# A change to a kernel

A Trainium2 kernel in raw Bass. Each change is traced through the code before it is run; then its result is given, and at the end why.

## The inputs

The reference program's inputs, by name, type and shape:

~~~text
L0_attn_u: float32 [4, 2048, 512]
L0_attn_a: float32 [512]
L0_attn_b: float32 [512]
L0_attn_c: float32 [512]
L0_attn_d: float32 [512]
L0_attn_gate_w: float32 [512, 512]
L0_attn_gate_b: float32 [512]
L0_attn_d_lr_u: float32 [512, 4]
L0_attn_d_lr_v: float32 [4, 512]
L0_ffn_gate_up_packed: int32 [2816, 64]
L0_ffn_gate_up_scales: float16 [4, 2816]
L0_ffn_down_packed: int32 [512, 176]
L0_ffn_down_scales: float16 [11, 512]
L0_c: float32 [4, 512]
L0_wmod: float32 [512, 3072]
~~~

## The kernel

This version passes the check below. Parts that the changes do not touch are left out, as marked.

~~~python
import numpy as np
import concourse.bass as bass
from concourse import mybir
from contextlib import ExitStack
F32 = mybir.dt.float32
F32R = mybir.dt.float32r
F16 = mybir.dt.float16
I32 = mybir.dt.int32
ALU = mybir.AluOpType
ACT = mybir.ActivationFunctionType
P = 128
def adaln_block_kernel(nc, u, a, b, c, d, gate_w, gate_b, d_lr_u, d_lr_v,
                       gu_packed, gu_scales, dn_packed, dn_scales, cond, wmod, out):
    NB, T, D = u.shape
    HID = gu_packed.shape[0] // 2
    RANK = d_lr_u.shape[1]
    NMOD = wmod.shape[1] // D
    TOK = 512
    NSUB = TOK // P
    TPB = T // TOK
    DC = D // P
    NCH = HID // P
    WPG = P // 8
# ... lines 24 to 27 left out
    xv = u.rearrange("b (j s p) d -> (b j) s p d", p=P, s=NSUB)
    ov = out.rearrange("b (j s p) d -> (b j) s p d", p=P, s=NSUB)
    ug_dram = nc.dram_tensor("ug_scratch", [NB * TPB, P, DC, TOK], F32).ap()
    xn_dram = nc.dram_tensor("xnew_scratch", [NB * TPB, NSUB, P, D], F32).ap()
    gb_dram = nc.dram_tensor("gb_scratch", [NB, D], F32).ap()
    with ExitStack() as ctx:
        def sb(name, shape, dt, scope=ctx):
            return scope.enter_context(nc.sbuf_tensor(name, shape, dt))
        def pb(name):
            return ctx.enter_context(nc.psum_tensor(name, [P, 512], F32))
        def sem(name):
# ... lines 39 to 47 stand in the diff
        ident = sb("ident", [P, P], F32)
        vec = sb("vec", [P, 5, DC], F32)
        modT = sb("modT", [P, NB, 5, DC], F32)
        modA = sb("modA", [P, 2, DC], F32)
# ... lines 52 to 59 left out
        stat = sb("stat", [P, 4, 6], F32)
        mvA = sb("mvA", [P, 2, 2], F32)
        mvP = sb("mvP", [P, 2, 2], F32)
        rsA = sb("rsA", [P, 2, 2], F32)
        rsP = sb("rsP", [P, 2, 2], F32)
        ssq = sb("ssq", [P, NSUB], F32)
        rms = sb("rms", [P, NSUB, 2], F32)
# ... lines 67 to 75 left out
        cT = sb("cT", [P, DC, NB], F32)
        crow, csig = xb[0:NB, 0, :], xb[0:NB, 1, :]
        with ExitStack() as early:
# ... lines 79 to 88 stand in the diff
        with ExitStack() as early:
            gpk = sb("gu_words", [P, 2 * NCH, D // 8], I32, early)
            dpk = sb("dn_words", [P, DC, HID // 8], I32, early)
            scl = sb("scales", [P, 2, 2 * HID], F16, early)
            raw = sb("raw", [P, 2, 512], F32, early)
            nib = sb("nib", [P, 2 * HID], I32, early)
            ident16 = sb("ident16", [P, P], F16, early)
        X1 = sb("ffn_x1", [P, DC, TOK], F32R)
# ... lines 97 to 106 stand in the diff
        ups = pb("up_ps")
        yps = [pb(f"y_ps{s}") for s in range(NSUB)]
        dq_banks = [ups] + yps[0:2]
        xT_banks = yps[2:4]
        NDQ = len(dq_banks)
        modps = gps
        S_ = {n: sem(n) for n in """
            cond_in vec_in lr_in gw_in gpk_in dpk_in ident_ok const_ok
            csig_ok silu_ok cT_mm cT_ok mod_mm mod_row modt_mm modt_ok mod_fix gb_saved
# ... lines 116 to 130 stand in the diff
        ug_in = sem("ug_in")
        xn_out = [sem(f"xn_out{i}") for i in range(2)]
        y_out = [sem(f"y_out{i}") for i in range(NSUB)]
        START = 1
        STARTED = {"dve": [S_[k] for k in ("gs_ok", "h_ok", "y_used")],
                   "pool": [S_[k] for k in ("out_ok", "h2_ok")],
# ... lines 137 to 151 stand in the diff
        for gi, (kind, c0, nc_) in enumerate(GROUPS):
            if kind == "gu":
                UNITS += [(gi, o, min(4, 2 * NCH - o), kind, c0, P * o) for o in range(0, 2 * NCH, 4)]
# ... lines 155 to 161 stand in the diff
            n_ = GROUPS[gi][2]
            v = nib[:, :].bitcast(F16)
            for i in range(nb_):
                blk = b0 + i if kind == "gu" else i * n_ + b0
                yield v[:, 2 * P * blk + 1:2 * P * (blk + 1):2]
        def dq_dst(uu, which):
            gi, b0, nb_, kind, ch, col = UNITS[uu]
            w = (W1, W2) if kind == "gu" else (V1, V2)
# ... lines 170 to 172 left out
        todo, unpacked = list(range(NU)), set()
        def some(n_, may_unpack=True):
            steps = []
            while todo and len(steps) < n_:
                first = todo[0] == 0 or UNITS[todo[0]][0] != UNITS[todo[0] - 1][0]
                if first and UNITS[todo[0]][0] not in unpacked:
                    if not may_unpack:
                        break
                    unpacked.add(UNITS[todo[0]][0])
                    steps.append(("unpack", UNITS[todo[0]][0]))
                elif todo[0] >= FIRST_UNDER_END and ("gate", TPB - 1, DC - 1) not in PROLOGUE:
# ... lines 184 to 215 left out
        def freed(eng, piece, m, r, bt):
            kind, s = piece
            if kind == "xT":
                eng.wait_ge(S_["hT_ok"], 4 * m + s + 1)
            elif kind == "gate":
                eng.wait_ge(S_["gate_sig"], 4 * m + s + 1)
            elif kind == "lr":
                eng.wait_ge(S_["lr_prod"], bt + 1)
            elif kind == "yT":
                eng.wait_ge(S_["x_new"], 4 * r + s + 1)
            else:
                eng.wait_ge(S_["x_next"], 4 * r + s + 1)
# ... lines 228 to 238 left out
        def bank_of(piece, j, with_a):
# ... lines 240 to 243 left out
        def _(sp):
            for first in STARTED["sp"]:
                sp.sem_inc(first, START)
            wmv = wmod.rearrange("(k p) (i d) -> i p k d", p=P, d=D)
# ... lines 248 to 251 left out
            def load_scales(gi):
# ... lines 253 to 257 left out
                else:
                    src, size = dn_scales[c0:c0 + n_, :].rearrange("g o -> (g o)").unsqueeze(0), n_ * D
                sp.dma_start(scl[:, gi % 2, 0:size], src.broadcast_to([P, size])).then_inc(scl_in[gi % 2], 16)
            def load_x_attn(m, s):
# ... lines 262 to 272 stand in the diff
            for s in range(NSUB):
                load_x_attn(0, s)
            sp.dma_start(gwr[:, :, :], gate_w.rearrange("(c p) d -> p c d", p=P)).then_inc(S_["gw_in"], 16)
# ... lines 276 to 279 left out
            with nc.allow_non_contiguous_dma(reason="small vectors by channel"):
                for i, v in enumerate((a, b, c, d, gate_b)):
                    sp.dma_start(vec[:, i, :], v.rearrange("(c p) -> p c", p=P)).then_inc(S_["vec_in"], 16)
                for c_ in range(DC):
                    sp.dma_start(lrv[:, c_, :], d_lr_v[:, P * c_:P * (c_ + 1)].rearrange("r p -> p r")
# ... lines 285 to 289 left out
            def store_ug(m, e):
                sp.wait_ge(S_["ug_done"], 4 * m + e + 1)
                sp.dma_start(ug_dram[m, :, e, :], ugo[:, e % 2, :]).then_inc(ug_out[e % 2], 16)
            def load_ug(r, m):
                if m is not None:
# ... lines 295 to 297 left out
                for k in range(2):
                    sp.wait_ge(ug_out[k], 32 * r + 32)
                sp.dma_start(chan[:, :, :], ug_dram[r, :, :, :]).then_inc(ug_in, 16)
            def load_x_prep(r, s, first):
                if s < 2:
                    if not first:
                        sp.wait_ge(S_["p_norm"], 4 * r)
                        sp.wait_ge(y_out[s], START + 16 * r - 16)
# ... lines 306 to 309 left out
                sp.dma_start(xb[:, s % 2, :], xv[r, s, :, :]).then_inc(xb_in[s % 2], 16)
# ... lines 311 to 313 left out
            def load_x_final(n, s, r):
# ... lines 315 to 319 left out
                else:
                    sp.wait_ge(y_out[s], START + 16 * n)
                    sp.wait_ge(xn_out[s % 2], 32 * n + 32)
                sp.dma_start(fin[s], xn_dram[n, s, :, :]).then_inc(fin_in[s], 16)
            def store_out(n, s):
                sp.wait_ge(S_["out_ok"], START + 4 * n + s + 1)
                sp.dma_start(ov[n, s, :, :], fin[s]).then_inc(y_out[s], 16)
# ... lines 327 to 334 left out
            for item in PROLOGUE:
                kind, q = item[0], item[1]
                if kind == "xT" and q < TPB - 1:
                    load_x_attn(q + 1, item[2])
                if kind == "mod" and q < NMOD - 1:
                    load_mod(q + 1)
                if kind == "modT" and q == 4:
                    sp.wait_ge(S_["mod_fix"], 2 * FIXES)
                    sp.dma_start(gb_dram, mrow[:, GB * D:(GB + 1) * D]).then_inc(S_["gb_saved"], 16)
# ... lines 344 to 352 left out
            for s in range(NSUB):
# ... lines 354 to 356 left out
            def step(n, j, with_a, with_p):
                m, r = n + TPB, n + 1
                if j == 0:
                    if not isinstance(n, int) or n > 0:
                        sp.wait_ge(S_["out_ok"], START + 4 * n)
                    sp.wait_ge(S_["dq_w2"], NU)
                    sp.wait_ge(S_["gb_saved"], 16)
                    bt = n // TPB if isinstance(n, int) else (n_batch[0])
# ... lines 365 to 384 stand in the diff
                for j in range(TPB):
                    step(TPB * bt + j, j, True, True)
            for j in range(TPB):
                step(TPB * (NB - 1) + j, j, False, j < TPB - 1)
            for s in range(NSUB):
                sp.wait_ge(y_out[s], START + 16 * NB * TPB)
            sp.wait_ge(S_["gb_saved"], 16)
            for k in range(2):
                sp.wait_ge(xn_out[k], 32 * NB * TPB)
                sp.wait_ge(ug_out[k], 32 * NB * TPB)
        @block.gpsimd
        def _(pool):
            for first in STARTED["pool"]:
                pool.sem_inc(first, START)
            nc.gpsimd.memset(ident[:, :], 0.0).then_inc(S_["const_ok"], 1)
# ... lines 400 to 403 left out
            nc.gpsimd.affine_select(out=ident[:, :], in_=ident[:, :], compare_op=ALU.not_equal, fill=1.0,
                                    base=0, pattern=[[-1, P]], channel_multiplier=1).then_inc(S_["ident_ok"], 1)
            pool.wait_ge(S_["ident_ok"], 1)
            nc.gpsimd.tensor_copy(ident16[:, :], ident[:, :]).then_inc(S_["ident_ok"], 1)
            def rstd(mv, rs, s, got, mid, done, idx):
                pool.wait_ge(S_[got], idx + 1)
                nc.gpsimd.tensor_tensor(rs[:, s % 2, 0:1], mv[:, s % 2, 1:2], k_eps[:, 0:1],
                                        ALU.add).then_inc(S_[mid], 1)
# ... lines 412 to 414 left out
            def rstd_a(m, s):
                rstd(mvA, rsA, s, "a_mv", "a_eps", "a_rstd", 4 * m + s)
            def rstd_p(r, s):
                rstd(mvP, rsP, s, "p_mv", "p_eps", "p_rstd", 4 * r + s)
            def final(n):
                for s in range(NSUB):
                    pool.wait_ge(S_["sq_ok"], START + 4 * n + s + 1)
                    nc.gpsimd.tensor_tensor(rms[:, s, 0:1], ssq[:, s:s + 1], k_eps[:, 1:2],
                                            ALU.add).then_inc(S_["rms_a"], 1)
                    pool.wait_ge(S_["rms_a"], 4 * n + s + 1)
                    nc.gpsimd.tensor_tensor(rms[:, s, 1:2], rms[:, s, 0:1], k_pow[:, :],
                                            ALU.pow).then_inc(S_["rms_ok"], 1)
            def dq_low(uu):
                pool.wait_ge(S_["dq_w1"], uu + 1)
                nc.gpsimd.tensor_tensor(dq_dst(uu, 1), raw[:, uu % 2, 0:P * UNITS[uu][2]], dq_dst(uu, 0).bitcast(F32),
                                        ALU.subtract).then_inc(S_["dq_w2"], 1)
# ... lines 431 to 437 stand in the diff
            for item in PROLOGUE:
                kind, q = item[0], item[1]
                if kind == "norm":
                    rstd_a(q, 2 * item[2])
                    rstd_a(q, 2 * item[2] + 1)
                if kind == "dq":
                    dq_low(q)
                if kind == "yT" and q:
# ... lines 446 to 469 stand in the diff
            for j in range(TPB):
                step(TPB * (NB - 1) + j, j, False, j < TPB - 1)
        @block.scalar
        def _(act):
            for first in STARTED["act"]:
                act.sem_inc(first, START)
            def batch_cols(dst, rows, bt, done):
                for i, row in enumerate(rows):
                    src = modT[:, bass.ds(bt, 1), row, :] if not isinstance(bt, int) else modT[:, bt:bt + 1, row, :]
                    ins = nc.scalar.activation(dst[:, i:i + 1, :], src, ACT.Copy)
                ins.then_inc(S_[done], 1)
                act.wait_ge(S_[done], bt + 1)
            def x_evac(m, s, j, first_piece_wait):
                if j == 0 and s == 0:
                    batch_cols(modA, (SA, CA), bt_of(m), "modA_ok")
                act.wait_ge(S_["xT_mm"], 4 * m + s + 1)
                if s == 0 and first_piece_wait is not None:
                    act.wait_ge(S_["x2_ok"], first_piece_wait)
                if s == 0 and early_tile(m) and m >= 2:
                    act.wait_ge(S_["ug_done"], 4 * m - 4)
                src = xT_banks[s % 2] if early_tile(m) else bank_of(("xT", s), j, True)
                for c_ in range(DC):
                    ins = nc.scalar.activation(hT_of(m)[:, c_, P * s:P * (s + 1)], src[:, P * c_:P * (c_ + 1)],
                                               ACT.Identity, bias=modA[:, 0, c_:c_ + 1], scale=modA[:, 1, c_:c_ + 1])
                ins.then_inc(S_["hT_ok"], 1)
            def gate_sig(m, e):
                act.wait_ge(S_["gate_mm"], 4 * m + e + 1)
                if e < 2:
# ... lines 498 to 500 left out
                    else:
                        act.wait_ge(y_out[2 + e], START + 16 * (m - TPB))
# ... lines 503 to 507 left out
            def h_evac(r, s, j_r, ffn_before):
# ... lines 509 to 512 left out
                for c_ in range(DC):
                    ins = nc.scalar.activation(chan[:, c_, P * s:P * (s + 1)], src[:, P * c_:P * (c_ + 1)],
                                               ACT.Identity, bias=modP[:, 0, c_:c_ + 1], scale=modP[:, 1, c_:c_ + 1])
                ins.then_inc(S_["x_next"], 1)
            def split_x(r, c_, ffn_before):
                if c_ == 0:
                    act.wait_ge(S_["x_next"], 4 * r + 4)
                    if ffn_before:
                        act.wait_ge(S_["u_mm"], NCH * r)
                nc.scalar.activation(X1[:, c_, :], chan[:, c_, :], ACT.Copy).then_inc(S_["x1_ok"], 1)
            def chunk_sig(n, i):
                q = NCH * n + i
                act.wait_ge(S_["g_mm"], q + 1)
                act.wait_ge(S_["h2_ok"], START + (q - 1 if i else q))
                if i == 1:
                    act.wait_ge(S_["sq_ok"], START + 4 * n)
                nc.scalar.activation(S[:, i % 2, :], gps[:, :], ACT.Sigmoid, scale=SHIFT_UP).then_inc(S_["sig_ok"], 1)
            def chunk_h1(n, i):
                q = NCH * n + i
                act.wait_ge(S_["h_ok"], START + q + 1)
                if i == 0:
                    act.wait_ge(S_["y_mm"], START + 4 * n)
                else:
                    act.wait_ge(S_["d_mm"], START + (NCH - 1) * n + i - 1)
                nc.scalar.activation(H1[:, i % 2, :], S[:, i % 2, :], ACT.Copy).then_inc(S_["h1_ok"], 1)
            def final(n):
                act.wait_ge(S_["h2_ok"], START + NCH * n + NCH - 1)
                for s in range(NSUB):
                    act.wait_ge(S_["y_mm"], START + 4 * n + s + 1)
                    if s:
                        act.wait_ge(S_["sq_ok"], START + 4 * n + s)
                    nc.scalar.activation(S[:, 1, :], yps[s][:, :], ACT.Square, scale=float(D) ** -0.5,
                                         accum_out=ssq[:, s:s + 1]).then_inc(S_["sq_ok"], 1)
# ... lines 546 to 551 left out
            nc.scalar.activation(cT[:, :, :], bank[0][:, 0:DC * NB].rearrange("p (c b) -> p c b", b=NB),
                                 ACT.Copy).then_inc(S_["cT_ok"], 1)
            def mod(t):
                i = MODS[t]
                act.wait_ge(S_["mod_mm"], t + 1)
                dst, src = mrow[:, D * i:D * (i + 1)], modps[0:NB, :]
                if i in (SB, CB):
                    dst = dst.rearrange("b (c j w) -> b c w j", j=8, w=WPG)
# ... lines 560 to 562 left out
            def mod_T(t):
                act.wait_ge(S_["modt_mm"], MOD_T.index(t) + 1)
                nc.scalar.activation(modT[:, :, MODS[t], :],
                                     modps[:, 0:DC * NB].rearrange("p (c b) -> p b c", b=NB),
                                     ACT.Copy).then_inc(S_["modt_ok"], 1)
            def dq(uu):
                if uu == GROUP_END[DC - 1] and uu < FIRST_UNDER_END:
                    act.wait_ge(S_["gb_saved"], 16)
                if uu == FIRST_UNDER_END:
                    act.wait_ge(S_["ug_done"], 4 * TPB)
                    act.wait_ge(S_["xT_mm"], 4 * TPB)
                act.wait_ge(S_["dq_raw"], uu + 1)
                nc.scalar.activation(dq_dst(uu, 0), raw[:, uu % 2, 0:P * UNITS[uu][2]],
                                     ACT.Copy).then_inc(S_["dq_w1"], 1)
# ... lines 577 to 580 left out
            for k in range(DC):
                act.wait_ge(S_["gw_mm"], k + 1)
                nc.scalar.activation(WG[:, k, :], bank[k % 2][:, :], ACT.Copy).then_inc(S_["gw_ok"], 1)
# ... lines 584 to 586 left out
            for item in PROLOGUE:
# ... lines 588 to 590 left out
                elif kind == "gate":
                    gate_sig(q, item[2])
                elif kind == "dq":
                    dq(q)
                elif kind == "mod":
                    mod(q)
                elif kind == "modT":
                    mod_T(q)
                elif kind == "hT2":
                    if q == 0:
                        act.wait_ge(S_["modt_ok"], len(MOD_T))
                    h_evac(0, q, 0, False)
# ... lines 603 to 608 stand in the diff
                    chunk_sig(n, i)
                    chunk_h1(n, i)
                    if with_a:
# ... lines 612 to 617 stand in the diff
                    if with_p:
                        for s in {8: (0,), 9: (1,), 10: (2, 3)}.get(i, ()):
                            h_evac(r, s, (j + 1) % TPB, True)
                if with_p:
                    for c_ in range(DC):
                        split_x(r, c_, True)
                final(n)
# ... lines 625 to 631 left out
        def _(dve):
            for first in STARTED["dve"]:
                dve.sem_inc(first, START)
            def norm_rows(m, h):
                s0 = 2 * h
# ... lines 637 to 647 stand in the diff
                nc.vector.bn_aggr(mvA[:, 1, :], stat[:, 1, :]).then_inc(S_["a_mv"], 1)
                norm_a(m, s0 + 1)
# ... lines 650 to 668 stand in the diff
                dve.wait_ge(S_["ug_done"], 4 * m + 4)
                nc.vector.reduce_sum(umean[:, :], usum[:, :, :], mybir.AxisListType.X).then_inc(S_["um_done"], 1)
            def new_coef(bt):
                dve.wait_ge(S_["lr_in"], 16 * (1 + DC))
                dve.wait_ge(S_["lr_mm"], bt + 1)
                by_rank = bank_of(("lr", 0), 0, True)[:, 0:RANK].unsqueeze(1).broadcast_to([P, DC, RANK])
                nc.vector.tensor_tensor(lrp[:, :, :], by_rank, lrv[:, :, :], ALU.mult).then_inc(S_["lr_prod"], 1)
                dve.wait_ge(S_["lr_prod"], bt + 1)
                nc.vector.reduce_sum(dlr[:, :], lrp[:, :, :], mybir.AxisListType.X).then_inc(S_["lr_sum"], 1)
                dve.wait_ge(S_["lr_sum"], bt + 1)
                nc.vector.scalar_tensor_tensor(out=deff[:, :], in0=dlr[:, :],
                                               scalar=1.0 / (T * max(1.0, float(RANK))), in1=vec[:, 3, :],
                                               op0=ALU.mult, op1=ALU.add).then_inc(S_["d_eff"], 1)
                ga = modT[:, bt, GA, :] if isinstance(bt, int) else \
                    modT[:, bass.ds(bt, 1), GA, :].rearrange("p o c -> p (o c)")
                nc.vector.tensor_tensor(coef[:, 0, :], bc_[:, :], ga, ALU.mult).then_inc(S_["d_tmp"], 1)
                dve.wait_ge(S_["d_eff"], bt + 1)
                nc.vector.tensor_tensor(coef[:, 1, :], deff[:, :], ga, ALU.mult).then_inc(S_["coef_ok"], 1)
            def scan(r, e, j):
                k = 4 * r + e
                if e == 0:
                    dve.wait_ge(ug_in, 16 * r + 16)
                    bt = bt_of(r)
                    dve.wait_ge(S_["coef_ok"], bt + 1)
                    dve.wait_ge(S_["d_tmp"], bt + 1)
                if e < 2:
                    if not (isinstance(r, int) and r == 0):
                        dve.wait_ge(S_["hT2_mm"], 4 * r)
                        dve.wait_ge(y_out[2 + e], START + 16 * (r - 1))
# ... lines 698 to 709 left out
                else:
                    dve.wait_ge(S_["carry_ok"], 4 * (r - 1) + e + 1)
                    nc.vector.tensor_tensor_scan(st, aa[:, e:e + 1].broadcast_to([P, TOK]), chan[:, e, :],
                                                 carry[:, e:e + 1], ALU.mult, ALU.add).then_inc(S_["p_scan"], 1)
                dve.wait_ge(S_["p_scan"], k + 1)
                nc.vector.tensor_copy(carry[:, e:e + 1], st[:, TOK - 1:TOK]).then_inc(S_["carry_ok"], 1)
# ... lines 716 to 725 left out
            def add_x(r, s, after=None):
# ... lines 727 to 731 left out
                nc.vector.tensor_tensor(xb[:, s % 2, :], bank_of(("yT", s), 0, True)[:, :], xb[:, s % 2, :],
                                        ALU.add).then_inc(S_["x_new"], 1)
# ... lines 734 to 739 left out
                nc.vector.bn_stats(stat[:, 2 + s % 2, :], xb[:, s % 2, :]).then_inc(S_["p_stat"], 1)
            def aggr_p(r, s):
                nc.vector.bn_aggr(mvP[:, s % 2, :], stat[:, 2 + s % 2, :]).then_inc(S_["p_mv"], 1)
            def norm_p(r, s, after=None):
# ... lines 744 to 749 left out
                if after is not None:
                    dve.wait_ge(S_["p_stat"], 4 * r + after + 1)
                dst = two[:, s % 2, :].rearrange("p (g j w) -> p g w j", j=8, w=WPG)
                src = xb[:, s % 2, :].rearrange("p (g w j) -> p g w j", j=8, w=WPG)
                nc.vector.tensor_scalar(dst, src, mvP[:, s % 2, 0:1], rsP[:, s % 2, 1:2],
                                        ALU.subtract, ALU.mult).then_inc(S_["p_norm"], 1)
                if after is not None:
                    aggr_p(r, after)
            def split_x(r, c_):
                dve.wait_ge(S_["x1_ok"], 4 * r + c_ + 1)
                nc.vector.tensor_tensor(X2[:, c_, :], chan[:, c_, :], X1[:, c_, :].bitcast(F32),
                                        ALU.subtract).then_inc(S_["x2_ok"], 1)
            def chunk_h(n, i, between=None):
                q = NCH * n + i
                s_ = S[:, i % 2, :]
                dve.wait_ge(S_["sig_ok"], q + 1)
                nc.vector.scalar_tensor_tensor(out=s_, in0=gps[:, :], scalar=SHIFT_UP, in1=s_,
                                               op0=ALU.mult, op1=ALU.mult).then_inc(S_["gs_ok"], 1)
                if between is not None:
                    between()
                dve.wait_ge(S_["u_mm"], q + 1)
# ... lines 771 to 777 stand in the diff
                        dve.wait_ge(S_["out_ok"], START + 4 * n)
# ... lines 779 to 786 stand in the diff
            def bt_of(t):
                return t // TPB if isinstance(t, int) else cur["bt_" + str(cur["which"])]
            dve.wait_ge(S_["csig_ok"], 1)
# ... lines 790 to 800 left out
            def mod_fix(k, row):
                g_ = mrow[:, D * row:D * (row + 1)]
# ... lines 803 to 805 left out
                nc.vector.tensor_scalar(mtmp[:, :], mtmp[:, :], 1.0, None, ALU.subtract).then_inc(S_["mod_fix"], 1)
# ... lines 807 to 812 left out
            def dq_unpack(gi):
# ... lines 814 to 828 left out
                for j in range(8):
                    ins = nc.vector.tensor_scalar(out_[:, :, j, :] if kind == "gu" else out_[:, :, :, j, :], words,
                                                  28 - 4 * j, 3, ALU.logical_shift_left, ALU.arith_shift_right)
                ins.then_inc(S_["dq_top"], 1)
# ... lines 833 to 835 left out
            def dq(uu):
# ... lines 837 to 843 left out
                scale, dst = scl[:, part % 2, at:at + P * nb_], raw[:, uu % 2, 0:P * nb_]
                val = dq_banks[uu % NDQ][:, :].bitcast(F16)[:, 0:P * nb_]
                if kind == "gu":
                    scale = scale.rearrange("p (c w j) -> p c j w", w=WPG, j=8)
                    val = val.rearrange("p (c j w) -> p c j w", w=WPG, j=8)
                    dst = dst.rearrange("p (c j w) -> p c j w", w=WPG, j=8)
                nc.vector.tensor_tensor(dst, val, scale, ALU.mult).then_inc(S_["dq_raw"], 1)
            cur["which"] = "p"
            for item in PROLOGUE:
# ... lines 853 to 857 left out
                elif kind == "unpack":
                    dq_unpack(q)
                elif kind == "dq":
                    dq(q)
                elif kind == "fix":
                    mod_fix((GA, GB).index(MODS[q]), MODS[q])
                elif kind == "sum":
                    u_total(0, TPB - 1)
                elif kind == "deff":
                    dve.wait_ge(S_["modt_ok"], len(MOD_T))
                    new_coef(0)
                elif kind == "scan":
                    scan(0, q, 0)
                elif kind == "yT":
# ... lines 872 to 876 left out
                elif item == ("hT2", 1):
                    norm_p(0, 2, after=3)
                    norm_p(0, 3)
            for c_ in range(DC):
                split_x(0, c_)
            def step(n, j, bt, with_a, with_p):
                m, r = n + TPB, n + 1
# ... lines 884 to 895 stand in the diff
                        if i == 4 and j == TPB - 1:
                            u_total(bt + 1, m)
                        if i == 5 and j == TPB - 1:
# ... lines 899 to 911 left out
                            add_x(r, 3)
                            norm_p(r, 2, after=3)
                            norm_p(r, 3)
# ... lines 915 to 921 stand in the diff
            for j in range(TPB):
                step(TPB * (NB - 1) + j, j, NB - 1, False, j < TPB - 1)
        @block.tensor
        def _(pe):
            for first in STARTED["pe"]:
                pe.sem_inc(first, START)
            def attn_T(bk, m, s):
# ... lines 929 to 942 stand in the diff
                pe.wait_ge(S_["um_done"], bt + 1)
                for k in range(DC):
                    ins = nc.tensor.matmul(dst[:, 0:RANK], umean[:, k:k + 1].broadcast_to([P, P]), lru[:, k, :],
                                           start=(k == 0), stop=(k == DC - 1))
                ins.then_inc(S_["lr_mm"], 1)
            def y_T(bk, r, s):
                dst = bk.take(pe, ("yT", s), r=r)
                pe.wait_ge(S_["yT_ok"], 4 * r + 4)
                for e in range(DC):
                    ins = nc.tensor.transpose(dst[:, P * e:P * (e + 1)], chan[:, e, P * s:P * (s + 1)], ident[:, :])
                ins.then_inc(S_["yT_mm"], 1)
            def h_T(bk, r, s):
                dst = bk.take(pe, ("hT2", s), r=r)
                pe.wait_ge(S_["p_norm"], 4 * r + s + 1)
                for c_ in range(DC):
                    ins = nc.tensor.transpose(dst[:, P * c_:P * (c_ + 1)], two[:, s % 2, P * c_:P * (c_ + 1)], ident[:, :])
                ins.then_inc(S_["hT2_mm"], 1)
            def piece(bk, p, n, bt):
# ... lines 961 to 963 left out
                elif kind == "gate":
                    gate(bk, n + TPB, s)
                elif kind == "lr":
                    low_rank(bk, bt + 1)
                elif kind == "yT":
# ... lines 969 to 971 left out
            def project(dst, col, n, first, done):
                for k in range(DC):
                    if first:
                        pe.wait_ge(S_["x1_ok"], 4 * n + k + 1)
                    for w in (W1, W2):
                        nc.tensor.matmul(dst[:, :], w[:, k, col:col + P], X1[:, k, :],
                                         start=(k == 0 and w is W1), stop=False)
                for k in range(DC):
                    if first:
                        pe.wait_ge(S_["x2_ok"], 4 * n + k + 1)
                    ins = nc.tensor.matmul(dst[:, :], W1[:, k, col:col + P], X2[:, k, :],
                                           start=False, stop=(k == DC - 1))
                ins.then_inc(S_[done], 1)
            def down(n, i):
                q = NCH * n + i
                pe.wait_ge(S_["h1_ok"], q + 1)
                if i == 0:
                    pe.wait_ge(S_["y_used"], START + 4 * n)
                for s in range(NSUB):
                    for v in (V1, V2):
                        nc.tensor.matmul(yps[s][:, :], H1[:, i % 2, P * s:P * (s + 1)], v[:, i, :],
# ... lines 993 to 999 stand in the diff
                if i < NCH - 1:
                    ins.then_inc(S_["d_mm"], 1)
            pe.wait_ge(S_["ident_ok"], 2)
            pe.wait_ge(S_["silu_ok"], 1)
            for k in range(DC):
                ins = nc.tensor.transpose(bank[0][:, NB * k:NB * (k + 1)], csig[:, P * k:P * (k + 1)],
                                          ident[0:NB, 0:NB])
            ins.then_inc(S_["cT_mm"], 1)
            def mod(t):
# ... lines 1009 to 1014 left out
                for k in range(DC):
                    ins = nc.tensor.matmul(modps[0:NB, :], cT[:, k, :], wm[:, t % 2, k, :],
                                           start=(k == 0), stop=(k == DC - 1))
                ins.then_inc(S_["mod_mm"], 1)
            def mod_T(t):
# ... lines 1020 to 1023 left out
                for c_ in range(DC):
                    ins = nc.tensor.transpose(modps[:, NB * c_:NB * (c_ + 1)],
                                              mrow[:, D * i + P * c_:D * i + P * (c_ + 1)], ident[0:NB, 0:NB])
                ins.then_inc(S_["modt_mm"], 1)
# ... lines 1028 to 1033 left out
            for k in range(DC):
                if k >= 2:
                    pe.wait_ge(S_["gw_ok"], k - 1)
                for e in range(DC):
                    ins = nc.tensor.transpose(bank[k % 2][:, P * e:P * (e + 1)], gwr[:, e, P * k:P * (k + 1)],
                                              ident[:, :])
                ins.then_inc(S_["gw_mm"], 1)
            pe.wait_ge(S_["gw_ok"], DC)
            def dq(uu):
# ... lines 1043 to 1046 left out
                dst = dq_banks[uu % NDQ][:, :].bitcast(F16)
                for i, blk in enumerate(dq_blocks(uu)):
                    ins = nc.tensor.transpose(dst[:, P * i:P * (i + 1)], blk, ident16[:, :])
                ins.then_inc(S_["dq_mm"], 1)
            bk, bk_xT = Banks(), Banks(xT_banks)
            for item in PROLOGUE:
# ... lines 1053 to 1068 left out
                elif kind == "hT2":
                    h_T(bk, 0, q)
            pe.wait_ge(S_["dq_w2"], NU)
            SLOT = {1: [("xT", 0), ("xT", 1)], 2: [("xT", 2), ("xT", 3)], 3: [("gate", 0), ("gate", 1)],
                    4: [("gate", 2), ("gate", 3)], 5: [("lr", 0)],
                    7: [("yT", 0), ("yT", 1)], 8: [("yT", 2), ("hT2", 0)], 9: [("yT", 3), ("hT2", 1)],
                    10: [("hT2", 2), ("hT2", 3)]}
            def wanted(p, j, with_a, with_p):
                kind = p[0]
                if kind in ("xT", "gate"):
                    return with_a
                if kind == "lr":
                    return with_a and j == TPB - 1
                return with_p
            def step(bk, n, j, bt, with_a, with_p):
                for i in range(NCH):
                    q = NCH * n + i
                    pe.wait_ge(S_["gs_ok"], START + q)
                    project(gps, P * i, n, i == 0, "g_mm")
                    pe.wait_ge(S_["h_ok"], START + q)
                    project(ups, HID + P * i, n, i == 0, "u_mm")
                    ps = [p for p in SLOT.get(i, []) if wanted(p, j, with_a, with_p)]
                    for p in ps[:1]:
                        piece(bk, p, n, bt)
                    if i:
                        down(n, i - 1)
# ... lines 1095 to 1100 stand in the diff
                    step(bk, TPB * bt + j, j, bt, True, True)
            bk = Banks()
            bk.hist = [(("hT2", 2), None, TPB * (NB - 1), None), (("hT2", 3), None, TPB * (NB - 1), None)]
            for j in range(TPB):
# ... lines 1105 to 1124 left out
~~~

## The check

Each version is built for the chip and then run in the instruction-level simulator with its race detector on. The run must end, and the outputs must be finite and agree with the reference within bounds. A version can fail by a data race, a semaphore race, a deadlock, NaN or inf, wrong values, a read of memory that it has not written, or a refusal by the build. The simulator fills memory that was never written with NaN and refuses most reads of bytes that still belong to an earlier tile.

## Change 1, to the kernel above

~~~diff
--- before.py
+++ after.py
@@ -39,9 +39,14 @@
             return ctx.enter_context(nc.semaphore(name))
         W1 = sb("gu_w1", [P, DC, 2 * HID], F32R)
         W2 = sb("gu_w2", [P, DC, 2 * HID], F32R)
-        WG = sb("gate_wT", [P, DC, D], F32)
-        chan = sb("chan", [P, DC, TOK], F32)
-        xa = sb("xa", [P, 2, D], F32)
+        with ExitStack() as early:
+            WG = sb("gate_wT", [P, DC, D], F32, early)
+        WG2 = sb("gate_w2", [P, DC, D], F32R)
+        with ExitStack() as shared:
+            chan = sb("chan", [P, DC, TOK], F32, shared)
+            rows = sb("rows", [P, DC, TOK], F32, shared)
+        hT2 = sb("hT_2", [P, DC, TOK], F32R)
+        hT1 = sb("hT_1", [P, DC, TOK], F32R)
         xb = sb("xb", [P, 2, D], F32)
         two = sb("two", [P, 2, D], F32)
         ugo = sb("ugo", [P, 2, TOK], F32)
@@ -79,10 +84,9 @@
             wm = sb("wm", [P, 2, DC, D], F32, early)
             mrow = sb("mrow", [NB, NMOD * D], F32, early)
             mtmp = sb("mtmp", [NB, D], F32, early)
-            at_end = (NCH * 2 * D - 2 * DC * D - NMOD * D - D - DC * TOK - 2 * D)
+            at_end = (NCH * 2 * D - 2 * DC * D - NMOD * D - D - DC * TOK)
             sb("unused", [P, at_end], F32, early)
             chan_b = sb("chan_b", [P, DC, TOK], F32, early)
-            xa_b = sb("xa_b", [P, 2, D], F32, early)
             gwr = chan_b
         V1 = sb("dn_w1", [P, NCH, D], F32R)
         V2 = sb("dn_w2", [P, NCH, D], F32R)
@@ -97,10 +101,9 @@
         X2 = sb("ffn_x2", [P, DC, TOK], F32R)
         S = sb("silu_up", [P, 2, TOK], F32)
         H1 = sb("h1", [P, 2, TOK], F32R)
-        H2 = sb("h2", [P, 2, TOK], F32R)
-        ysc = sb("y_scaled", [P, 2, D], F32)
+        H2 = sb("h2", [P, TOK], F32R)
+        WG1 = sb("gate_hi", [P, DC, D], F32R)
         gbB = sb("gb_rows", [P, D], F32)
-        yo = [ugo[:, 0, :], ugo[:, 1, :], ysc[:, 0, :], ysc[:, 1, :]]
         fin = [xb[:, 0, :], xb[:, 1, :], two[:, 0, :], two[:, 1, :]]
         bank = [pb("bank0"), pb("bank1")]
         gps = pb("gate_ps")
@@ -116,15 +119,14 @@
             gw_mm gw_ok gw_dve vec_tanh vec_fix
             dq_mm dq_top dq_nib dq_raw dq_w1 dq_w2
             a_stat a_mv a_eps a_rstd a_norm xT_mm hT_ok modA_ok gate_mm gate_sig ug_done
-            um_done lr_mm lr_prod lr_sum d_eff d_tmp coef_ok
+            h1a_ok h2a_ok hsum_ok g_hi g_lo um_done lr_mm lr_prod lr_sum d_eff d_tmp coef_ok
             p_first p_scan carry_ok p_mul yT_ok yT_mm x_new p_stat p_mv p_eps p_rstd p_norm hT2_mm modP_ok x_next
             x1_ok x2_ok g_mm u_mm sig_ok gs_ok h_ok h1_ok h2_ok d_mm
             y_mm sq_ok rms_a rms_ok y_used out_ok gb_in
         """.split()}
         wm_in = [sem(f"wm_in{i}") for i in range(2)]
         scl_in = [sem(f"scl_in{i}") for i in range(2)]
-        xa_in = [sem(f"xa_in{i}") for i in range(2)]
-        xab_in = [sem(f"xab_in{i}") for i in range(2)]
+        xa_in = [sem(f"xa_in{i}") for i in range(NSUB)]
         xb_in = [sem(f"xb_in{i}") for i in range(2)]
         fin_in = [sem(f"fin_in{i}") for i in range(NSUB)]
         ug_out = [sem(f"ug_out{i}") for i in range(2)]
@@ -137,15 +139,14 @@
                    "pe": [S_[k] for k in ("y_mm", "d_mm")], "sp": y_out, "act": [S_["sq_ok"]]}
         def early_tile(m):
             return isinstance(m, int) and m < TPB
-        def rows_of(m, s):
-            return (xa_b if early_tile(m) and s >= 2 else xa)[:, s % 2, :]
         def hT_of(m):
             return chan_b if early_tile(m) and m % 2 else chan
-        def rows_in(eng, m, s):
-            if early_tile(m):
-                eng.wait_ge((xab_in if s >= 2 else xa_in)[s % 2], 16 * m + 16)
-            else:
-                eng.wait_ge(xa_in[s % 2], 32 * m - 16 * TPB + 16 * (s // 2) + 16)
+        def wide(j, with_a):
+            return not with_a or j == TPB - 1
+        def yo(s, j, with_a):
+            return rows[:, s - 2, :] if s >= 2 and wide(j, with_a) else ugo[:, s % 2, :]
+        def late(j, with_a):
+            return () if j == TPB - 1 else (2, 3) if with_a else (3,)
         GROUPS = [("gu", g, 1) for g in range(DC)] + [("dn", c_, min(4, NCH - c_)) for c_ in range(0, NCH, 4)]
         FIXES = 4
         UNITS = []
@@ -155,7 +156,7 @@
             else:
                 UNITS += [(gi, c_, DC, kind, c0 + c_, 0) for c_ in range(nc_)]
         NU = len(UNITS)
-        FIRST_UNDER_END = NU - NCH + (NCH * D - DC * TOK - 2 * D) // D
+        FIRST_UNDER_END = NU - NCH + (NCH * D - DC * TOK) // D
         GROUP_END = [sum(1 for x in UNITS if x[0] <= gi) for gi in range(len(GROUPS))]
         def dq_blocks(uu):
             gi, b0, nb_, kind, ch, col = UNITS[uu]
@@ -262,11 +263,9 @@
                 if early_tile(m):
                     if m:
                         sp.wait_ge(S_["xT_mm"], 4 * m + s - 3)
-                    arrived = xab_in if s >= 2 else xa_in
-                else:
-                    sp.wait_ge(S_["xT_mm"], 4 * m + s - 1)
-                    arrived = xa_in
-                sp.dma_start(rows_of(m, s), xv[m, s, :, :]).then_inc(arrived[s % 2], 16)
+                elif s == 0:
+                    sp.wait_ge(S_["gate_mm"], 4 * m)
+                sp.dma_start(rows[:, s, :], xv[m, s, :, :]).then_inc(xa_in[s], 16)
             sp.dma_start(crow, cond).then_inc(S_["cond_in"], 16)
             load_mod(0)
             load_mod(1)
@@ -365,20 +364,20 @@
                     sp.dma_start(gbB[:, :], gb_dram[bt:bt + 1, :].broadcast_to([P, D]) if isinstance(bt, int)
                                  else gb_dram[bass.ds(bt, 1), :].broadcast_to([P, D])).then_inc(S_["gb_in"], 16)
                 if with_a:
-                    for s in range(NSUB):
-                        load_x_attn(m, s)
-                        if s == 1 and j:
-                            for s_out in range(NSUB):
-                                store_out(n - 1, s_out)
+                    if j == 0:
+                        for s in range(NSUB):
+                            load_x_attn(m, s)
                     for e in range(DC):
                         store_ug(m, e)
+                    if j < TPB - 1:
+                        for s in range(NSUB):
+                            load_x_attn(m + 1, s)
                 if with_p:
                     prep(r, m if with_a else None, first=False)
                 for s in range(NSUB):
                     load_x_final(n, s, r if with_p else None)
-                if not with_a or j == TPB - 1:
-                    for s in range(NSUB):
-                        store_out(n, s)
+                for s in range(NSUB):
+                    store_out(n, s)
             n_batch = [None]
             with sp.Fori(0, NB - 1) as bt:
                 n_batch[0] = bt
@@ -431,7 +430,11 @@
             def chunk_h2(n, i):
                 q = NCH * n + i
                 pool.wait_ge(S_["h1_ok"], q + 1)
-                nc.gpsimd.tensor_tensor(H2[:, i % 2, :], S[:, i % 2, :], H1[:, i % 2, :].bitcast(F32),
+                if i:
+                    pool.wait_ge(S_["d_mm"], START + (NCH - 1) * n + i)
+                else:
+                    pool.wait_ge(S_["y_mm"], START + 4 * n)
+                nc.gpsimd.tensor_tensor(H2[:, :], S[:, i % 2, :], H1[:, i % 2, :].bitcast(F32),
                                         ALU.subtract).then_inc(S_["h2_ok"], 1)
             for s in range(NSUB):
                 rstd_a(0, s)
@@ -446,24 +449,42 @@
                     rstd_p(0, q - 1)
                 if item == ("hT2", 1):
                     rstd_p(0, NSUB - 1)
+            for k in range(DC):
+                pool.wait_ge(S_["g_hi"], k + 1)
+                nc.gpsimd.tensor_tensor(WG2[:, k, :], WG[:, k, :], WG1[:, k, :].bitcast(F32),
+                                        ALU.subtract).then_inc(S_["g_lo"], 1)
             def step(n, j, with_a, with_p):
                 for i in range(NCH):
                     if with_a and i in (0, 1):
                         rstd_a(n + TPB, 2 * i)
                         rstd_a(n + TPB, 2 * i + 1)
+                    for s in (late(j - 1, with_a) if i == 0 and j else ())[:-1]:
+                        add_out(n - 1, s, j - 1, with_a)
                     chunk_h2(n, i)
-                    if with_a and i == 0 and j:
-                        add_out(n - 1, NSUB - 1)
+                    if i == 0 and j:
+                        add_out(n - 1, NSUB - 1, j - 1, with_a)
+                    if with_a and i in (3, 4):
+                        for e in (2 * i - 6, 2 * i - 5):
+                            h_sum(n + TPB, e)
                     if with_p:
                         for s in {7: (0, 1), 8: (2,), 9: (3,)}.get(i, ()):
                             rstd_p(n + 1, s)
                 final(n)
-                for s in range(NSUB if not with_a or j == TPB - 1 else NSUB - 1):
-                    add_out(n, s)
-            def add_out(n, s):
+                for s in range(NSUB - len(late(j, with_a))):
+                    add_out(n, s, j, with_a)
+            def h_sum(m, e):
+                pool.wait_ge(S_["h2a_ok"], 4 * (m - TPB) + e + 1)
+                if e < 2:
+                    pool.wait_ge(ug_out[e], 32 * m)
+                    pool.wait_ge(S_["out_ok"], START + 4 * (m - TPB))
+                else:
+                    pool.wait_ge(ug_out[e % 2], 32 * m + 16)
+                nc.gpsimd.tensor_tensor(ugo[:, e % 2, :], rows[:, e, :], chan[:, e, :], ALU.add
+                                        ).then_inc(S_["hsum_ok"], 1)
+            def add_out(n, s, j, with_a):
                 pool.wait_ge(fin_in[s], 16 * n + 16)
                 pool.wait_ge(S_["y_used"], START + 4 * n + s + 1)
-                nc.gpsimd.tensor_tensor(fin[s], yo[s], fin[s], ALU.add).then_inc(S_["out_ok"], 1)
+                nc.gpsimd.tensor_tensor(fin[s], yo(s, j, with_a), fin[s], ALU.add).then_inc(S_["out_ok"], 1)
             with pool.Fori(0, NB - 1) as bt:
                 for j in range(TPB):
                     step(TPB * bt + j, j, True, True)
@@ -603,6 +624,13 @@
             act.wait_ge(S_["dq_w2"], NU)
             for c_ in range(DC):
                 split_x(0, c_, False)
+            act.wait_ge(S_["gate_mm"], 4 * TPB)
+            for k in range(DC):
+                nc.scalar.activation(WG1[:, k, :], WG[:, k, :], ACT.Copy).then_inc(S_["g_hi"], 1)
+            def split_h(m):
+                act.wait_ge(S_["hT_ok"], 4 * m + 4)
+                for k in range(DC):
+                    nc.scalar.activation(hT1[:, k, :], chan[:, k, :], ACT.Copy).then_inc(S_["h1a_ok"], 1)
             def step(n, j, with_a, with_p):
                 m, r = n + TPB, n + 1
                 for i in range(NCH):
@@ -612,6 +640,8 @@
                         if i in (1, 2):
                             for s in (2 * i - 2, 2 * i - 1):
                                 x_evac(m, s, j, 4 * n + 4)
+                        if i == 2:
+                            split_h(m)
                         if i in (3, 4):
                             for e in (2 * i - 6, 2 * i - 5):
                                 gate_sig(m, e)
@@ -637,11 +667,11 @@
                 k = 4 * m + s0
                 dve.wait_ge(S_["a_norm"], k)
                 dve.wait_ge(S_["a_mv"], k)
-                rows_in(dve, m, s0)
-                nc.vector.bn_stats(stat[:, 0, :], rows_of(m, s0)).then_inc(S_["a_stat"], 1)
-                rows_in(dve, m, s0 + 1)
+                dve.wait_ge(xa_in[s0], 16 * m + 16)
+                nc.vector.bn_stats(stat[:, 0, :], rows[:, s0, :]).then_inc(S_["a_stat"], 1)
+                dve.wait_ge(xa_in[s0 + 1], 16 * m + 16)
                 dve.wait_ge(S_["a_stat"], k + 1)
-                nc.vector.bn_stats(stat[:, 1, :], rows_of(m, s0 + 1)).then_inc(S_["a_stat"], 1)
+                nc.vector.bn_stats(stat[:, 1, :], rows[:, s0 + 1, :]).then_inc(S_["a_stat"], 1)
                 nc.vector.bn_aggr(mvA[:, 0, :], stat[:, 0, :]).then_inc(S_["a_mv"], 1)
                 dve.wait_ge(S_["a_stat"], k + 2)
                 norm_a(m, s0)
@@ -650,19 +680,19 @@
             def norm_a(m, s):
                 k = 4 * m + s
                 dve.wait_ge(S_["a_rstd"], k + 1)
-                nc.vector.tensor_scalar(rows_of(m, s), rows_of(m, s), mvA[:, s % 2, 0:1], rsA[:, s % 2, 1:2],
+                nc.vector.tensor_scalar(rows[:, s, :], rows[:, s, :], mvA[:, s % 2, 0:1], rsA[:, s % 2, 1:2],
                                         ALU.subtract, ALU.mult).then_inc(S_["a_norm"], 1)
             def gated(m, e, j):
                 k = 4 * m + e
                 dve.wait_ge(S_["gate_sig"], k + 1)
-                if e < 2:
-                    if not (isinstance(m, int) and m == 0):
-                        dve.wait_ge(ug_out[e % 2], 32 * m)
-                    if not isinstance(m, int):
-                        dve.wait_ge(S_["out_ok"], START + 4 * (m - TPB))
-                else:
-                    dve.wait_ge(ug_out[e % 2], 32 * m + 16)
-                nc.vector.scalar_tensor_tensor(out=ugo[:, e % 2, :], in0=hT_of(m)[:, e, :], scalar=1.0,
+                if early_tile(m):
+                    if k >= 2:
+                        dve.wait_ge(ug_out[e % 2], 32 * m + 16 * (e // 2))
+                    h_ = hT_of(m)[:, e, :]
+                else:
+                    dve.wait_ge(S_["hsum_ok"], k - 4 * TPB + 1)
+                    h_ = ugo[:, e % 2, :]
+                nc.vector.scalar_tensor_tensor(out=ugo[:, e % 2, :], in0=h_, scalar=1.0,
                                                in1=two[:, e % 2, :], op0=ALU.mult, op1=ALU.mult,
                                                accum_out=usum[:, e, j:j + 1]).then_inc(S_["ug_done"], 1)
             def u_total(bt, m):
@@ -771,7 +801,12 @@
                 dve.wait_ge(S_["gs_ok"], START + q + 1)
                 nc.vector.scalar_tensor_tensor(out=s_, in0=ups[:, :], scalar=SHIFT_UP, in1=s_,
                                                op0=ALU.mult, op1=ALU.mult).then_inc(S_["h_ok"], 1)
-            def final(n, bt, subs):
+            def split_h(m):
+                for k in range(DC):
+                    dve.wait_ge(S_["h1a_ok"], 4 * (m - TPB) + k + 1)
+                    nc.vector.tensor_tensor(hT2[:, k, :], chan[:, k, :], rows[:, k, :],
+                                            ALU.subtract).then_inc(S_["h2a_ok"], 1)
+            def final(n, bt, j, with_a, subs):
                 for s in subs:
                     if s == 0:
                         dve.wait_ge(S_["gb_in"], 16 * bt + 16)
@@ -779,8 +814,12 @@
                     if s < 2:
                         done = min(n + 1 + TPB, NB * TPB) if isinstance(n, int) else n + 1 + TPB
                         dve.wait_ge(ug_out[s], 32 * done)
+                    elif not wide(j, with_a):
+                        dve.wait_ge(S_["out_ok"], START + 4 * n + s - 1)
+                    elif with_a:
+                        dve.wait_ge(S_["gate_mm"], 4 * (n + 1 + TPB))
                     dve.wait_ge(S_["rms_ok"], 4 * n + s + 1)
-                    nc.vector.scalar_tensor_tensor(out=yo[s], in0=yps[s][:, :], scalar=rms[:, s, 1:2],
+                    nc.vector.scalar_tensor_tensor(out=yo(s, j, with_a), in0=yps[s][:, :], scalar=rms[:, s, 1:2],
                                                    in1=gbB[:, :], op0=ALU.mult, op1=ALU.mult
                                                    ).then_inc(S_["y_used"], 1)
             cur = {}
@@ -884,12 +923,16 @@
                 cur["bt_p"] = bt + 1 if j == TPB - 1 else bt
                 for i in range(NCH):
                     if i == 0 and j:
-                        chunk_h(n, i, between=lambda: final(n - 1, bt, (NSUB - 1,)))
+                        rest = late(j - 1, with_a)
+                        chunk_h(n, i, between=lambda: final(n - 1, bt, j - 1, with_a, rest[:1]))
+                        final(n - 1, bt, j - 1, with_a, rest[1:])
                     else:
                         chunk_h(n, i)
                     if with_a:
                         if i in (0, 1):
                             norm_rows(m, i)
+                        if i == 2:
+                            split_h(m)
                         if i in (3, 4):
                             for e in (2 * i - 6, 2 * i - 5):
                                 gated(m, e, j)
@@ -915,7 +958,7 @@
                 if with_p:
                     for c_ in range(DC):
                         split_x(r, c_)
-                final(n, bt, range(NSUB if j == TPB - 1 else NSUB - 1))
+                final(n, bt, j, with_a, range(NSUB - len(late(j, with_a))))
             with dve.Fori(0, NB - 1) as bt:
                 for j in range(TPB):
                     step(TPB * bt + j, j, bt, True, True)
@@ -929,14 +972,27 @@
                 dst = bk.take(pe, ("xT", s), m=m)
                 pe.wait_ge(S_["a_norm"], 4 * m + s + 1)
                 for c_ in range(DC):
-                    ins = nc.tensor.transpose(dst[:, P * c_:P * (c_ + 1)], rows_of(m, s)[:, P * c_:P * (c_ + 1)], ident[:, :])
+                    ins = nc.tensor.transpose(dst[:, P * c_:P * (c_ + 1)], rows[:, s, P * c_:P * (c_ + 1)], ident[:, :])
                 ins.then_inc(S_["xT_mm"], 1)
             def gate(bk, m, e):
                 dst = bk.take(pe, ("gate", e), m=m)
-                pe.wait_ge(S_["hT_ok"], 4 * m + 4)
-                for k in range(DC):
-                    ins = nc.tensor.matmul(dst[:, :], WG[:, k, P * e:P * (e + 1)], hT_of(m)[:, k, :],
-                                           start=(k == 0), stop=(k == DC - 1))
+                if early_tile(m):
+                    pe.wait_ge(S_["hT_ok"], 4 * m + 4)
+                    for k in range(DC):
+                        ins = nc.tensor.matmul(dst[:, :], WG[:, k, P * e:P * (e + 1)], hT_of(m)[:, k, :],
+                                               start=(k == 0), stop=(k == DC - 1))
+                else:
+                    for k in range(DC):
+                        if e == 0:
+                            pe.wait_ge(S_["h1a_ok"], 4 * (m - TPB) + k + 1)
+                        for w in (WG1, WG2):
+                            nc.tensor.matmul(dst[:, :], w[:, k, P * e:P * (e + 1)], hT1[:, k, :],
+                                             start=(k == 0 and w is WG1), stop=False)
+                    for k in range(DC):
+                        if e == 0:
+                            pe.wait_ge(S_["h2a_ok"], 4 * (m - TPB) + k + 1)
+                        ins = nc.tensor.matmul(dst[:, :], WG1[:, k, P * e:P * (e + 1)], hT2[:, k, :],
+                                               start=False, stop=(k == DC - 1))
                 ins.then_inc(S_["gate_mm"], 1)
             def low_rank(bk, bt):
                 dst = bk.take(pe, ("lr", 0), bt=bt)
@@ -993,7 +1049,7 @@
                                          start=(i == 0 and v is V1), stop=False)
                 pe.wait_ge(S_["h2_ok"], START + q + 1)
                 for s in range(NSUB):
-                    ins = nc.tensor.matmul(yps[s][:, :], H2[:, i % 2, P * s:P * (s + 1)], V1[:, i, :],
+                    ins = nc.tensor.matmul(yps[s][:, :], H2[:, P * s:P * (s + 1)], V1[:, i, :],
                                            start=False, stop=(i == NCH - 1))
                     if i == NCH - 1:
                         ins.then_inc(S_["y_mm"], 1)
@@ -1095,6 +1151,7 @@
                     for p in ps[1:]:
                         piece(bk, p, n, bt)
                 down(n, NCH - 1)
+            pe.wait_ge(S_["g_lo"], DC)
             with pe.Fori(0, NB - 1) as bt:
                 bk.hist = [(("hT2", 2), None, TPB * bt, None), (("hT2", 3), None, TPB * bt, None)]
                 for j in range(TPB):
~~~

### Trace

1. The diff in order.
 - Buffers: `WG` goes into a scope that closes and `WG2` (F32R) follows it. `chan` and new `rows` share a closed scope, followed by `hT2` and `hT1`. `xa` is gone.
 - `at_end` grows by 2*D and `xa_b` is gone.
 - `H2` becomes one slot, `ysc` goes, `WG1` is added.
 - Semaphores `h1a_ok h2a_ok hsum_ok g_hi g_lo` are new, and `xa_in` is one per s.
 - `wide`, `yo(s,j,with_a)` and `late` are new; `FIRST_UNDER_END` moves.
 - SP: loads of tile m+1 move behind the `store_ug` calls of a step, and all stores are in their own step.
 - Pool: `chunk_h2` waits, the `WG2` split, `h_sum`, late `add_out`.
 - ACT: `WG1` copy, `split_h`. DVE: `norm_rows` on `rows`, `gated`, `split_h`, `final`. PE: `gate` in three F32R products, single `H2`, `g_lo`.

2. Aliases. Does `hT2 = chan - rows` use the wrong operand, since `hT1` is the high part? The closed scope frees `chan` and `rows`, each DC*TOK*4 bytes. `hT2` and `hT1` take the same offsets in that order. So `rows[:, k, :]` is `hT1[:, k, :]` read as F32, and `hT2` is written in place over `chan`. Likewise `WG2` lies over `WG`. The split is right, and `rows + chan` in `h_sum` restores h.

3. Space. `SLOT` uses chunk 10, so NCH is at least 11. With D = TOK = 512 and DC = 4, NCH = 12 would put even the old large tensors above 208 KiB, so NCH = 11. Bytes: W1+W2 90112; V1+V2 45056; WG2, hT2, hT1, X1, X2, WG1 6*8192 = 49152; xb, two, ugo, S, H1 5*4096 = 20480; H2 and gbB 4096. The sum is 208896. The usable figure in the Trainium skill's SBUF page is about 208 KiB, leaving about 4,000 for `ident` (512), `vec` (80), the statistics and the low-rank vectors. Some of those declarations are left out. Three RANK-sized arrays cost 48*RANK bytes, 1536 at RANK 32. It probably fits but cannot be closed exactly. The second early scope is 5632+2816+11264+4096+11264+256 = 35328, below the 36864 laid over it.

4. `WG1` lies at offset 26624 to 34816 of that overlay, on `nib` (23808 to 35072). ACT writes it after `act.wait_ge(S_["dq_w2"], NU)`, and every PE read of `nib` precedes `dq_w2` through `dq_raw` and `dq_w1`. `gbB` overlays `nib` and `ident16`, and its load follows SP's `dq_w2` wait. Closed.

5. First early region: wm + mrow + mtmp + unused + chan_b = NCH*2*D words, so `chan_b` ends with V2. `FIRST_UNDER_END = NU - 11 + 7 = NU - 4`: the V2 chunks from 7 up lie under it, which matches four chunks of 512 words. Closed; the `PROLOGUE` build is left out.

6. Weight split. ACT waits `gate_mm` 4*TPB, so every early gate has read `WG`. It copies to `WG1` and increments `g_hi`. Pool waits `g_hi` k+1 and writes in place. PE waits `g_lo` DC. ACT's read of slice k completes before Pool writes it. The in-place subtraction stays on each core's own partitions, so the skill's Pool warning on cross-core reads is not met. Closed.

7. `rows` life, m = TPB, j = 0. SP waits `out_ok` from the previous batch (when n > 0) and `gate_mm` 4*m, then loads. DVE waits `xa_in[s]` 16*m+16 and normalises; PE transposes; ACT evacuates and waits `hT_ok` 4*m+4 before writing `hT1`, so all four transposes are complete. DVE waits `h1a_ok` for slice k before overwriting `chan` slice k. PE waits `h1a_ok` then `h2a_ok`. Load m+1 follows `store_ug(m, 3)`, whose `ug_done` 4*m+4 follows all four `hsum_ok`; its `gate_mm` wait covers PE. Early loads wait `xT_mm` 4*m+s-3, the transpose of (m-1, s). No unordered reuse.

8. `ugo`. `h_sum(m,0)` waits `ug_out[0]` 32*m and `out_ok` START+4n; e = 2 waits 32*m+16. `gated` waits `hsum_ok` k-4*TPB+1: for m = TPB, e = 0 that is 1. Early: k = 2 waits 16, k = 4 waits 32. One store per semaphore is in flight, so the skill's warning about two DMAs sharing one semaphore does not apply.

9. `final` outputs. Not wide: s = 2 writes `ugo[:,0]` after `out_ok` START+4n+1, which is `add_out(n,0)`; s = 3 waits START+4n+2. Wide with attention: `rows[:,0]` and `rows[:,1]` wait `gate_mm` 4*(n+1+TPB), and DVE itself has waited every `hsum_ok`. Wide without attention: the `out_ok` START+4n wait printed in `final` covers tile n-1. Pool and DVE pass the same j and with_a, so both pick the same buffer.

10. Can the late pieces lock up? Take step n, j = 1. Pool waits first for `a_mv` from `norm_rows(m,0)`, which DVE reaches after `chunk_h(n,0)` and finals 2 and 3. Those need `out_ok` START+4(n-1)+2, done by Pool in the previous step, and `u_mm`, which PE issues without `y_used`. PE's `down(n,0)` waits for all four `y_used`, and DVE supplies the fourth after `h_ok`. SP sits in `store_out(n-1,2)` meanwhile, but loads for m were issued before it. For j = 0, `late` of the last tile is empty. No cycle.

11. Single `H2`. Chunk i waits `d_mm` START+10n+i, the end of `down(n,i-1)`; chunk 0 waits `y_mm` START+4n. `down(n,i-1)` needs h2 of i-1 and not of i, so with the `y_used` pieces of step 10 supplied i = 1 and i = 10 both progress. At i = 3 Pool's `chunk_h2` needs `down(n,2)`, behind gate 0 on PE, which needs ACT and DVE `split_h` only. Then `h_sum` 0 and 1 release `gated`. At i = 4, `h_sum(2)` needs the store of e = 0, which SP can issue since `add_out(n-1,3)` ran at i = 0. Closed.

12. Operands. Both matmul sides are F32R, written as F32R by ACT, DVE or Pool from SBUF. Start is set only on the first product of each gate, in a whole bank taken by `bk.take`, and the group closes with `stop` at the last k. The numerical form is the same three-term split as `project`. No GpSimd operand is in PSUM.

13. Weighing. No race, count error or cycle was found. The riskiest new access is DVE writing `rows[:,0]` in `final`, closed by `dve.wait_ge(S_["gate_mm"], 4 * (n + 1 + TPB))`. The residual risk is the roughly 4,000 bytes of slack in step 3, then something in the left-out prologue. The forecast is that the version passes.

Verdict before the run: it passes the check (chance of passing: 83 in 100).

### Result

The version read memory that it had not written, or went out of bounds.

~~~text
RuntimeError: Attempt to read data for sbuf tensor rows (id: 11) accessed memory that's potentially conflicting with
  - hT_1 (line 35, 
~~~

## Trying a fix

The message refuses a read through `rows` because its bytes conflict with `hT_1`; the remaining list is cut, and 35 is the allocation helper's line. Step 2 saw the alias but took the old name as harmless. For m = TPB, ACT's `split_h` writes `hT1[:, k, :]` over `rows` and increments `h1a_ok`; DVE's added `split_h` then reads those bytes as `rows[:, k, :]`. That read set it off. The bytes are wanted, so the repair must name their present owner: `hT1[:, k, :].bitcast(F32)`, the form `WG1` and `X1` already use. Pool's `h_sum` repeats the slip twice: `rows` holds `hT1`, and `chan` holds `hT2` after `h2a_ok`. Both operands need the new names. DVE's `chan` operand is still the last written there and stays.

~~~diff
--- before.py
+++ after.py
@@ -480,5 +480,5 @@
                 else:
                     pool.wait_ge(ug_out[e % 2], 32 * m + 16)
-                nc.gpsimd.tensor_tensor(ugo[:, e % 2, :], rows[:, e, :], chan[:, e, :], ALU.add
+                nc.gpsimd.tensor_tensor(ugo[:, e % 2, :], hT1[:, e, :].bitcast(F32), hT2[:, e, :].bitcast(F32), ALU.add
                                         ).then_inc(S_["hsum_ok"], 1)
             def add_out(n, s, j, with_a):
@@ -805,5 +805,5 @@
                 for k in range(DC):
                     dve.wait_ge(S_["h1a_ok"], 4 * (m - TPB) + k + 1)
-                    nc.vector.tensor_tensor(hT2[:, k, :], chan[:, k, :], rows[:, k, :],
+                    nc.vector.tensor_tensor(hT2[:, k, :], chan[:, k, :], hT1[:, k, :].bitcast(F32),
                                             ALU.subtract).then_inc(S_["h2a_ok"], 1)
             def final(n, bt, j, with_a, subs):
~~~

Each read now names the tensor that last wrote its bytes; addresses, values, counts and space stay the same. PE needs `g_lo` DC before the transposes that lead to this read, so the similar in-place `WG2` split had already run, one slice at a time. Later `rows` and `chan` reads follow fresh writes under those names. What remains is a race or value fault that the stop hid in the late gates or `final`; passing is likely. Chance of passing: 85 in 100.

The patched version passed the check.

The run confirms that the message is gone and no second fault shows; the patched version was not run on a chip. Addresses, values and waits are the same as before, so the patch quiets the ownership check rather than changing the program, and it gives up nothing of the change. The message gives no instruction, but by the printed waits DVE's `split_h` makes the first read through `rows` after `hT1` is first written: `h_sum` waits for its `h2a_ok`. The `h_sum` hunk was not tested alone.

## Why change 1 failed

The deciding rule is the check's refusal of a read of bytes that still belong to an earlier tile. As the run applies it, most reads through one tensor's name of bytes that another tensor last wrote are refused, even when the writer has finished and the reader has waited for it.

Before the change no split of this kind existed: `xa` and `chan` had their own bytes, and the late gates read `chan` by its own name.

By the code a chip would get the same values from either name, so only the checker objects (not run on a chip).

The trace in hindsight. Step 2 went wrong. It found that "`rows[:, k, :]` is `hT1[:, k, :]` read as F32" and that `hT2` lies over `chan`, then ended with "The split is right". It tested only whether the bytes held the right values, and left out who owned them, although the check states its refusal.

The same step passed `rows + chan` in `h_sum`, where both names are stale. Step 7 followed the life of `rows` by semaphores alone, so its "No unordered reuse" settles order and not ownership. Step 13 then ranked the write to `rows` in `final` as the riskiest access, though a write followed by a read under one name does not draw this refusal.

The byte sums of steps 3 to 5 recount correctly. The roughly 4,000 bytes of slack were not the fault, and the patched version passes with the same allocations.

To carry over. When a change lays one raw SBUF tensor over another through a closed scope, list for every read the name that last wrote those bytes; under this check most reads through the old name are refused until the bytes are written again under that name, however well semaphores order them.
